# A change to a kernel

A Trainium2 kernel in raw Bass. Each change is traced through the code before it is run; then its result is given, and at the end why.

## The inputs

The reference program's inputs, by name, type and shape:

~~~text
x: float32 [8192, 128]
adj: float32 [8192, 8192]
L0_gnn_gcn_w: float32 [128, 128]
L0_gnn_gcn_b: float32 [128]
L0_gnn_ln_g: float32 [128]
L0_gnn_ln_b: float32 [128]
L0_gnn_w_in: float32 [128, 512]
L0_gnn_conv_w: float32 [256, 4]
L0_gnn_conv_b: float32 [256]
L0_gnn_w_xp: float32 [256, 40]
L0_gnn_w_dt: float32 [8, 256]
L0_gnn_b_dt: float32 [256]
L0_gnn_A_log: float32 [256, 16]
L0_gnn_D_skip: float32 [256]
L0_gnn_w_out: float32 [256, 128]
L0_ffn_W_ih: float32 [512, 128]
L0_ffn_W_hh: float32 [512, 128]
L0_ffn_b_ih: float32 [512]
L0_ffn_b_hh: float32 [512]
L0_ffn_W_lin: float32 [2, 128]
L0_ffn_b_lin: float32 [2]
L0_ffn_fw_att: float32 [1, 128]
L0_ffn_bw_att: float32 [1, 128]
~~~

## The kernel

This version passes the check below. Parts that the changes do not touch are left out, as marked.

~~~python
from contextlib import ExitStack
import numpy as np
import concourse.bass as bass
from concourse import mybir
N = 8192
D = 128
P = 128
CH = 512
NC = N // CH
BLK = N // P
PB = 4
PIECES = BLK // PB
RING = 4
XG = 16
GB = BLK // XG
DIRECT = NC - 3
DI = 256
HV = DI // P
DS = 16
TAPS = 4
HALO = TAPS - 1
DR = 8
BC = 2 * DS
XPW = 3 * BC + DR
SEG = 32
WARM = 32
NSEG = N // SEG
SPC = CH // SEG
HS = NSEG // 2
BG = 2
EPS = 1e-5
TOL = 2.0 ** -21
LN_EXP = "natural_log_exp_and_others"
PARTS = 3
WSIZE = dict(gcn=D, w_in=2 * DI, w_xp=HV * XPW, w_dt=DI, w_out=HV * D, w_ih=4 * D, w_hh=4 * D)
WOFF, _o = {}, 0
for _n, _s in WSIZE.items():
    WOFF[_n] = _o
    _o += _s
WTOT = _o
VSIZE = dict(gcn_b=1, ln_g=1, ln_b=1, conv_b=HV, conv_w=HV * TAPS, b_dt=HV, d_skip=HV, fw=1, bw=1,
             a_log=HV * DS, w_lin=2, b_lin=2, go_ih=2, go_hh=2)
VOFF, _o = {}, 0
for _n, _s in VSIZE.items():
    VOFF[_n] = _o
    _o += _s
VTOT = _o
SHARED = [("gcn", 0, "pre"), ("mean", 1, "pre"), ("var", 2, "pre"), ("out", 3, "post"),
# ... lines 49 to 51 left out
PRE_STEPS = sum(s[2] == "pre" for s in SHARED)
POST_STEPS = sum(s[2] == "post" for s in SHARED)
def shared_index(step, k, pre, post):
    if isinstance(k, int):
        before = PRE_STEPS * (min(k, NC + 1) - 1) + POST_STEPS * max(0, k - 3)
    else:
        before = (PRE_STEPS + POST_STEPS) * k - (PRE_STEPS + 3 * POST_STEPS)
    names = [s[0] for s in SHARED if (pre and s[2] == "pre") or (post and s[2] == "post")]
    return before + names.index(step)
def drains(k):
    return isinstance(k, int) and k >= NC
def planned(k, s, stage):
    late = dict(pre=8, post=3)[stage]
    if not drains(k) or s < late:
        return s
    return None if s == late else s - 1
def wait(eng, sem, value):
    if not (isinstance(value, int) and value <= 0):
        eng.wait_ge(sem, value)
def build(nc, adj_t, x_rows, x_t, weights, vectors, lstm_bias, out_t):
    F32, BF, I32 = mybir.dt.float32, mybir.dt.bfloat16, mybir.dt.int32
    ALU, ACT, AX = mybir.AluOpType, mybir.ActivationFunctionType, mybir.AxisListType
    x1_dram = nc.dram_tensor("x1_scratch", (NC, P, CH), F32, kind="Internal").ap()
    xl_dram = nc.dram_tensor("xl_scratch", (NC, P, CH), F32, kind="Internal").ap()
    ctx = ExitStack()
    with ctx:
        def sb(name, shape, dt=F32):
            return ctx.enter_context(nc.sbuf_tensor(name, shape, dt))
        def sem(name):
            return ctx.enter_context(nc.semaphore(name))
# ... lines 82 to 85 left out
        xls = ring[:, :].rearrange("p (c t) -> p c t", c=NC)
        w_sb = sb("w_sb", [P, WTOT])
        v_sb = sb("v_sb", [P, VTOT])
        sel = sb("sel", [PARTS * BC, BC * P], BF)
        mean_w = sb("mean_w", [P, P])
        ones_w = sb("ones_w", [P, P])
        eps = sb("eps", [P, 1])
        a_neg = sb("a_neg", [P, HV * DS])
        negbw = sb("negbw", [P, 1])
        go_bias = sb("go_bias", [P, 2])
        bc_parts = [sb(f"bc_parts{i}", [PARTS * BC, CH], BF) for i in range(2)]
        bc_mid = sb("bc_mid", [PARTS * BC, CH], BF)
        hstate = sb("hstate", [P, DS * HV])
        bias_in = sb("bias_in", [PARTS * BC, 2 * P])
        bias_mid = sb("bias_mid", [PARTS * BC, P], BF)
        bias_w = sb("bias_w", [PARTS * BC, P], BF)
        flag = sb("flag", [1, 1], I32)
        WORK = 29 * 1024 + 512
        work = sb("work", [P, WORK])
        at = [0]
        def carve(n):
            a = at[0]
            at[0] += n
            assert at[0] <= WORK, at[0]
            return work[:, a:a + n]
        def halves(ap):
            return ap.rearrange("p (h t) -> p h t", h=HV)
# ... lines 113 to 141 left out
        tg_c_half = tg_c.rearrange("p (k b s) -> p b k s", k=2, b=2)
        c_st = tg_c[:, NSEG:2 * NSEG]
        sg = [carve(3 * HS) for _ in range(2)]
# ... lines 145 to 149 left out
        alive = carve(1)
        passes = carve(1)
        wlin = carve(P)
        tie = carve(1)
        bw_total = carve(1)
        fin_all = ring[:, 0:N]
        bias_cols = sel[:, :].rearrange("p (n m) -> p n m", m=P)[:, 0:BG, 0:HS]
        def W(name, lo=0, hi=None):
            o = WOFF[name]
            return w_sb[:, o + lo:o + (WSIZE[name] if hi is None else hi)]
        def V(name, i=0):
            return v_sb[:, VOFF[name] + i:VOFF[name] + i + 1]
        bank = [ctx.enter_context(nc.psum_tensor(f"bank{i}", [P, CH], F32)) for i in range(8)]
        mixed, shared = bank[0], bank[2]
        da = [bank[1][:, :], bank[7][:, :]]
        da_drain = [[xh[:, (4 + HV * i + h) * CH:(5 + HV * i + h) * CH] for h in range(HV)] for i in range(2)]
        y_bank = [bank[0], bank[7]]
        ident = xh[:, CH:CH + P]
        c_sb = [xh[:, (2 + i) * CH:(3 + i) * CH] for i in range(2)]
        b_bank = [bank[3], bank[4]]
        c_bank = [bank[5], bank[6]]
        gates = [[bank[0], bank[1]], [bank[2], bank[3]]]
        count_ps = bank[4]
        l_bank = [bank[5], bank[6]]
        def sems(names):
            return [sem(n) for n in names.split()]
        consts_in, bias_loaded = sems("consts_in bias_loaded")
        consts_ready, sel_ready, init_done, bias_ready = sems("consts_ready sel_ready init_done bias_ready")
        x_in = [sem(f"x_in{i}") for i in range(XG)]
        adj_in = [sem(f"adj_in{i}") for i in range(RING)]
        xt_in = [sem(f"xt_in{i}") for i in range(2)]
        row_sum, row_mean, row_centred, row_sq = sems("row_sum row_mean row_centred row_sq")
        row_var, row_ln, row_rstd, xn_ready = sems("row_var row_ln row_rstd xn_ready")
        adj_used, mixed_copied = sems("adj_used mixed_copied")
# ... lines 184 to 190 left out
        scan_done, state_saved, hc_done, y_added = sems("scan_done state_saved hc_done y_added")
        c_copied, y_summed, ident_ready = sems("c_copied y_summed ident_ready")
        skip_ready, y_skip, y_ready = sems("skip_ready y_skip y_ready")
        x1_stored, psq_ready, prstd_ready = sems("x1_stored psq_ready prstd_ready")
        xl_ready, xl_stored, xls_in = sems("xl_ready xl_stored xls_in")
        lstm_init, guess_ready, gates_ready = sems("lstm_init guess_ready gates_ready")
        sg_ready, ig_fc_ready = sems("sg_ready ig_fc_ready")
        cell_ready, tc_ready, hid_ready = sems("cell_ready tc_ready hid_ready")
        agree_ready, agree_sum, flag_ready = sems("agree_ready agree_sum flag_ready")
        flag_seen, check_step = sems("flag_seen check_step")
        logit_ready, wsel_ready, inc_set, inc_ready = sems("logit_ready wsel_ready inc_set inc_ready")
        carry_ready, h2_ready, fwd_done, inc_bw_ready = sems("carry_ready h2_ready fwd_done inc_bw_ready")
        bwd_done, total_ready, x1_in, out_ready, out_done = sems("bwd_done total_ready x1_in out_ready out_done")
        block = ctx.enter_context(nc.Block())
        def iterations(eng, step):
            def flags(k):
                return k < NC, 1 <= k <= NC, 2 <= k <= NC + 1, 3 <= k <= NC + 2
            for k in range(4):
                step(k, k % 2, *flags(k))
            with eng.Fori(4, NC - 1, 2) as k:
                step(k, 0, True, True, True, True)
                step(k + 1, 1, True, True, True, True)
            for k in range(NC, NC + 3):
                step(k, k % 2, *flags(k))
        def by_chunk(eng, step):
            for c in range(2):
                step(c, c)
            with eng.Fori(2, NC - 1, 2) as c:
                step(c, 0)
                step(c + 1, 1)
        def make_xl(eng, ops, k):
            eng.wait_ge(prstd_ready, k - 2)
            if isinstance(k, int) and k - 3 >= DIRECT:
                dest = xls[:, k - 3, :]
                eng.wait_ge(adj_used, PIECES * NC)
            else:
                dest = xlc
                wait(eng, xl_stored, 16 * (k - 3))
            ops.tensor_tensor(out=dest.rearrange("p (t s) -> p s t", s=SPC), in0=xd.rearrange("p (s t) -> p s t", s=SPC),
                              in1=prs.rearrange("p (s t) -> p s t", s=SPC), op=ALU.mult).then_inc(xl_ready, 1)
        @block.sync
        def _(sp):
            def load_x(g):
                cols = slice(g * GB * D, (g + 1) * GB * D)
                sp.dma_start(xh[:, cols], x_rows[:, cols]).then_inc(x_in[g], 16)
            for g in range(2):
                load_x(g)
            def step(k, par, adj, pre, scan, post):
                if post:
                    wait(sp, x1_stored, 16 * (k - 4))
                    sp.dma_start(xt[1 - par], x_t[k - 3]).then_inc(xt_in[1 - par], 16)
                if adj:
                    for j in range(PIECES):
                        r = j % RING
                        wait(sp, adj_used, PIECES * k + (j - RING + 1))
                        sp.dma_start(ring[:, r * PB * CH:(r + 1) * PB * CH],
                                     adj_t[k, :, j * PB * CH:(j + 1) * PB * CH]).then_inc(adj_in[r], 16)
                        if isinstance(k, int) and k == 0:
                            if j + 2 < XG:
                                load_x(j + 2)
                            if j == PIECES - 1:
                                sp.dma_start(w_sb[:, :], weights).then_inc(consts_in, 16)
                                sp.dma_start(v_sb[:, :], vectors).then_inc(consts_in, 16)
            iterations(sp, step)
            sp.wait_ge(adj_used, PIECES * NC)
            sp.wait_ge(xl_stored, 16 * DIRECT)
            sp.dma_start(xls[:, 0:DIRECT, :], xl_dram[0:DIRECT].rearrange("c p t -> p c t")).then_inc(xls_in, 16)
            sp.wait_ge(x1_stored, 16 * NC)
            sp.wait_ge(xl_ready, NC)
            sp.dma_start(x1_all.rearrange("p (c t) -> p c t", c=NC), x1_dram.rearrange("c p t -> p c t")).then_inc(x1_in, 16)
            for i in range(NC):
                sp.wait_ge(out_ready, i + 1)
                sp.dma_start(out_t[i], fin_all[:, i * CH:(i + 1) * CH]).then_inc(out_done, 16)
            sp.wait_ge(out_done, 16 * NC)
        @block.tensor
        def _(pe):
            def step(k, par, adj, pre, scan, post):
                if isinstance(k, int) and k == 1:
                    pe.wait_ge(consts_in, 32)
                    pe.wait_ge(consts_ready, 1)
                    pe.wait_ge(sel_ready, 4)
                cs = k - 2
                def shared_step(name):
                    i = shared_index(name, k, pre, post)
                    wait(pe, shared_read, i)
                    out = shared[:, :]
                    if name == "gcn":
                        pe.wait_ge(mixed_copied, k)
                        ins = [(W("gcn"), m1)]
                    elif name == "mean":
# ... lines 281 to 304 left out
                    for n, (a, b) in enumerate(ins):
                        last = nc.tensor.matmul(out, a, b, start=(n == 0), stop=(n == len(ins) - 1))
                    last.then_inc(shared_written, 1)
                def spread(bank_, used, ready, row, n):
                    if used is not None:
                        wait(pe, used, DS * cs + (n - 1))
                    nc.tensor.matmul(bank_[n % 2][:, :], sel[:, row * P:(row + 1) * P],
                                     bc_parts[par][:, :], start=True, stop=True).then_inc(ready, 1)
                def spread_c(n):
                    if drains(k) and (cs > NC - 2 or n >= 2):
                        pe.wait_ge(c_copied, DS * (cs - (NC - 2)) + (n - 1))
                        spread(c_bank, None, c_ready, DS + n, n)
                    else:
                        spread(c_bank, hc_done, c_ready, DS + n, n)
                def mid_slot(s):
                    shared_steps(s, 0.5)
                    if scan and s > 0:
                        spread_c(s)
                def state_sum(n, c):
                    if n == 0:
                        pe.wait_ge(mixed_copied, NC)
                        pe.wait_ge(ident_ready, 2)
                        pe.wait_ge(y_skip, k - 2)
                    pe.wait_ge(hc_done, DS * c + n + 1)
                    for h in range(HV):
                        last = nc.tensor.matmul(y_bank[h][:, :], ident, hc[n % 2][:, h, :], start=(n == 0),
                                                stop=(n == DS - 1))
                    last.then_inc(y_summed, 1)
                def shared_steps(s, part):
                    for name, slot, stage in SHARED:
                        now = planned(k, s, stage)
                        if now is not None and slot == now + part and (pre if stage == "pre" else post):
                            shared_step(name)
                for s in range(16):
# ... lines 339 to 347 left out
                    if adj:
# ... lines 349 to 355 left out
                        for b in range(PB):
# ... lines 357 to 360 left out
                            last = nc.tensor.matmul(mixed[:, :], xn[:, j, :], a, start=(j == 0), stop=(j == BLK - 1))
                        last.then_inc(adj_used, 1)
                    else:
                        mid_slot(s)
                        if s < 2 and drains(k - 1):
                            state_sum(DS - 2 + s, cs - 1)
                        if scan and s >= 2:
                            state_sum(s - 2, cs)
            iterations(pe, step)
            pe.wait_ge(bias_ready, 1)
            pe.wait_ge(lstm_init, 2)
            pe.wait_ge(xls_in, 16)
            pass_no = pe.alloc_register("pe_pass")
            go_on = pe.alloc_register("pe_go")
            pe.reg_mov(pass_no, 0)
            pe.reg_mov(go_on, 1)
            def input_part(t, tau_par, b, alone=False):
                g = gates[b][tau_par]
                nc.tensor.matmul(g[:, 0:BG * HS], bias_w[:, :], bias_cols, start=True, stop=False, skip_group_check=True)
                for q in range(4):
                    last = nc.tensor.matmul(g[:, q * HS:(q + 1) * HS], W("w_ih", q * D, (q + 1) * D),
                                     xls[:, b * (NC // 2):(b + 1) * (NC // 2), bass.ds(t * SPC, SPC)],
                                     start=False, stop=alone and q == 3, skip_group_check=True)
                if alone:
                    last.then_inc(gates_ready, 1)
            def hidden_part(t, tau_par, b, done):
                g = gates[b][tau_par]
                wait(pe, hid_ready, done)
                for q in range(4):
                    last = nc.tensor.matmul(g[:, q * HS:(q + 1) * HS], W("w_hh", q * D, (q + 1) * D),
                                            hs[:, t, b * HS:(b + 1) * HS],
                                            start=False, stop=(q == 3), skip_group_check=True)
                last.then_inc(gates_ready, 1)
            def two_steps(t, done, first, last_pair, from_zero=False):
                for e in range(2):
                    for b in range(2):
                        if not (from_zero and e == 0):
                            hidden_part(t + e, e, b, 0 if first and e == 0 else done + 2 * (t + e) + (b - 1))
                        if not (last_pair and e == 1):
                            input_part(t + e + 1, 1 - e, b)
            def run_steps(begin, done, from_zero=False):
                for b in range(2):
                    if from_zero and b == 1:
                        pe.wait_ge(xl_ready, NC)
                    input_part(begin, 0, b, from_zero)
                two_steps(begin, done, True, False, from_zero)
                with pe.Fori(begin + 2, SEG - 3, 2) as t:
                    two_steps(t, done, False, False)
                two_steps(SEG - 2, done, False, True)
            run_steps(SEG - WARM, -2 * (SEG - WARM), from_zero=True)
            pe.wait_ge(guess_ready, 1)
            with pe.While(lambda: pe.snap(go_on)):
                pn = pe.snap(pass_no)
                run_steps(0, 2 * SEG * pn + 2 * WARM)
                pe.wait_ge(agree_ready, pn + 1)
                nc.tensor.matmul(count_ps[:, 0:1], ones_w[:, :], agree, start=True, stop=True).then_inc(agree_sum, 1)
                pe.wait_ge(flag_ready, pn + 1)
                pe.sem_inc(flag_seen, 1)
# ... lines 419 to 421 left out
            def chunk(i, q):
                wait(pe, wsel_ready, i - 1)
                nc.tensor.matmul(l_bank[q][:, :], wlin, hs[:, 1:SEG + 1, bass.ds(i * SPC, SPC)],
                                 start=True, stop=True).then_inc(logit_ready, 1)
            by_chunk(pe, chunk)
        @block.scalar
        def _(act):
            act.dma_start(bias_in[0:4, :], lstm_bias).then_inc(bias_loaded, 16)
            act.dma_start(bias_in[32:36, :], lstm_bias).then_inc(bias_loaded, 16)
            act.dma_start(bias_in[64:68, :], lstm_bias).then_inc(bias_loaded, 16)
            act.preload_act_table_set(LN_EXP)
            act.wait_ge(consts_ready, 1)
            for g in range(XG):
                blk = slice(GB * g, GB * g + GB)
                act.wait_ge(row_centred, g + 1)
                if g:
# ... lines 438 to 440 left out
                nc.scalar.activation(stat[:, 2, blk], stat[:, 1, blk], ACT.Ln,
                                     bias=eps[:, :], scale=1.0 / D).then_inc(row_ln, 1)
                act.wait_ge(row_ln, g + 1)
                nc.scalar.activation(stat[:, 3, blk], stat[:, 2, blk], ACT.Exp,
                                     scale=-0.5).then_inc(row_rstd, 1)
            act.wait_ge(consts_in, 32)
            o = VOFF["a_log"]
            nc.scalar.activation(a_neg[:, :], v_sb[:, o:o + HV * DS], ACT.Exp).then_inc(init_done, 1)
            def step(k, par, adj, pre, scan, post):
                cs, q = k - 2, 1 - par
                def written(name):
                    act.wait_ge(shared_written, shared_index(name, k, pre, post) + 1)
# ... lines 453 to 510 left out
                def post_part(s):
# ... lines 512 to 521 left out
                    if s == 7:
                        written("pvar")
                        nc.scalar.activation(prs, shared[:, :], ACT.Ln, bias=eps[:, :]).then_inc(shared_read, 1)
                        act.wait_ge(shared_read, shared_index("pvar", k, pre, post) + 1)
                        nc.scalar.activation(prs, prs, ACT.Exp, scale=-0.5).then_inc(prstd_ready, 1)
                    if s == 12:
                        if not (isinstance(k, int) and k - 3 >= DIRECT):
                            act.wait_ge(xl_ready, k - 2)
                            act.dma_start(xl_dram[k - 3], xlc).then_inc(xl_stored, 16)
                def copy_c(n):
                    act.wait_ge(c_ready, DS * cs + n + 1)
                    act.wait_ge(adj_used, PIECES * NC)
                    act.wait_ge(hc_done, DS * cs + (n - 1))
                    nc.scalar.activation(c_sb[n % 2], c_bank[n % 2][:, :], ACT.Copy).then_inc(c_copied, 1)
                for s in range(16):
                    if scan and drains(k) and s >= 1:
                        copy_c(s - 1)
                    if pre and s == 0:
                        act.wait_ge(adj_used, PIECES * k)
                        nc.scalar.activation(m1, mixed[:, :], ACT.Copy).then_inc(mixed_copied, 1)
                    if scan:
                        if s == 0:
                            act.wait_ge(dt_ready, cs + 1)
                        for h in range(HV):
                            if drains(k):
                                act.wait_ge(scan_done, HV * DS * cs + (HV * (s - 2) + h + 1))
                            else:
# ... lines 549 to 554 left out
                        post_part(planned(k, s, "post"))
                if scan and drains(k):
                    copy_c(DS - 1)
            iterations(act, step)
            act.preload_act_table_set("sigmoid_and_others")
            act.wait_ge(lstm_init, 2)
            act.wait_ge(bias_ready, 2)
            pass_no = act.alloc_register("act_pass")
            go_on = act.alloc_register("act_go")
            act.reg_mov(pass_no, 0)
            act.reg_mov(go_on, 1)
            def run_steps(begin, base):
                with act.Fori(begin, SEG - 1, 2) as t:
                    for e in range(2):
                        for b in range(2):
                            done = base + 2 * t + (2 * e + b + 1)
                            g = gates[b][e]
                            act.wait_ge(gates_ready, done)
                            nc.scalar.activation(tg_c_half[:, b, 0, :], g[:, 2 * HS:3 * HS], ACT.Tanh, bias=go_bias[:, 0:1])
                            nc.scalar.activation(sg[b][:, 0:2 * HS], g[:, 0:2 * HS], ACT.Sigmoid).then_inc(sg_ready, 1)
                            nc.scalar.activation(sg[b][:, 2 * HS:3 * HS], g[:, 3 * HS:4 * HS], ACT.Sigmoid,
                                                 bias=go_bias[:, 1:2])
                            act.wait_ge(cell_ready, done)
                            nc.scalar.activation(tc[b], c_st[:, b * HS:(b + 1) * HS], ACT.Tanh).then_inc(tc_ready, 1)
            run_steps(SEG - WARM, -2 * (SEG - WARM))
            with act.While(lambda: act.snap(go_on)):
                pn = act.snap(pass_no)
                run_steps(0, 2 * SEG * pn + 2 * WARM)
# ... lines 583 to 586 left out
            def scaled_sum(i, q):
                act.wait_ge(inc_ready, i + 1)
                wait(act, bwd_done, i - 1)
                nc.scalar.activation(inc_bw[q], inc[q][:, 1:CH + 1], ACT.Copy, scale=negbw[:, :]).then_inc(inc_bw_ready, 1)
            def chunk(i, q):
                wait(act, fwd_done, i - 1)
                nc.scalar.activation(h2[q].rearrange("p (s t) -> p t s", s=SPC),
                                     hs[:, 1:SEG + 1, bass.ds(i * SPC, SPC)], ACT.Copy, scale=2.0).then_inc(h2_ready, 1)
                if not (isinstance(i, int) and i == 0):
                    scaled_sum(i - 1, 1 - q)
# ... lines 597 to 600 left out
        def _(pool):
            nc.gpsimd.memset(sel[:, :], 0.0).then_inc(sel_ready, 1)
            view = sel[:, :].rearrange("p (n m) -> p n m", m=P)
            for g in range(PARTS):
                pool.wait_ge(sel_ready, g + 1)
                nc.gpsimd.affine_select(out=view, in_=view, compare_op=ALU.not_equal, fill=1.0, base=-BC * g,
                                        pattern=[[-1, BC], [0, P]], channel_multiplier=1).then_inc(sel_ready, 1)
            pool.wait_ge(consts_in, 32)
            def step(k, par, adj, pre, scan, post):
                cs, q = k - 2, 1 - par
                def pre_part(s):
                    if drains(k):
                        return
                    if s == 12:
                        pool.wait_ge(log_dt, k)
                        pool.wait_ge(rem_dt, k)
                        nc.gpsimd.tensor_tensor(out=wb, in0=wd, in1=wb, op=ALU.subtract).then_inc(sum_dt, 1)
                    if s == 13:
                        pool.wait_ge(sum_dt, k)
                        pool.wait_ge(pos_dt, HV * k)
                        nc.gpsimd.tensor_tensor(out=dt[q], in0=wa, in1=wb, op=ALU.add).then_inc(dt_ready, 1)
                    if s == 14:
                        pool.wait_ge(dt_ready, k)
                        nc.gpsimd.tensor_tensor(out=dtu[q], in0=dt[q], in1=u[q], op=ALU.mult).then_inc(dtu_ready, 1)
                def post_part(s):
                    if s == 0 and not drains(k):
                        pool.wait_ge(y_added, (DS - 1) * (k - 2))
                        pool.wait_ge(skip_ready, k - 2)
                        nc.gpsimd.tensor_tensor(out=yv, in0=yv, in1=acc, op=ALU.add).then_inc(y_skip, 1)
                        pool.wait_ge(y_skip, k - 2)
                        pool.wait_ge(sz_ready, k - 2)
                        nc.gpsimd.tensor_tensor(out=yv, in0=yv, in1=sz[q], op=ALU.mult).then_inc(y_ready, 1)
                    if s == 8 and not (isinstance(k, int) and k == NC + 2):
                        make_xl(pool, nc.gpsimd, k)
                def add(n):
                    pool.wait_ge(hc_done, DS * cs + n + 1)
                    if n > 1:
                        pool.wait_ge(y_added, (DS - 1) * cs + (n - 1))
                    nc.gpsimd.tensor_tensor(out=acc, in0=hc[0] if n == 1 else acc, in1=hc[n % 2],
                                            op=ALU.add).then_inc(y_added, 1)
                def make_hc(n):
                    pool.wait_ge(c_copied, DS * (cs - (NC - 2)) + n + 1)
                    pool.wait_ge(scan_done, HV * DS * cs + HV * (n + 1))
                    if n < 2:
                        pool.wait_ge(y_added, (DS - 1) * (NC - 2))
                    wait(pool, y_summed, DS * (cs - (NC - 2)) + (n - 1))
                    nc.gpsimd.tensor_tensor(out=hc[n % 2], in0=hb[n % 2],
                                            in1=c_sb[n % 2].unsqueeze(1).broadcast_to([P, HV, CH]),
                                            op=ALU.mult).then_inc(hc_done, 1)
                if drains(k) and k == NC:
                    pool.wait_ge(adj_used, PIECES * NC)
                    nc.gpsimd.memset(ident, 0.0).then_inc(ident_ready, 1)
                    pool.wait_ge(ident_ready, 1)
                    nc.gpsimd.affine_select(out=ident, in_=ident, compare_op=ALU.not_equal, fill=1.0, base=0,
                                            pattern=[[-1, P]], channel_multiplier=1).then_inc(ident_ready, 1)
                for s in range(16):
                    if post and s == 0:
                        post_part(s)
                    if scan and drains(k):
                        make_hc(s)
                    elif scan and s >= 2:
                        add(s - 1)
                    if pre:
                        pre_part(s)
                    if post and s > 0:
                        post_part(planned(k, s, "post"))
                if scan and not drains(k):
                    add(DS - 1)
            iterations(pool, step)
            def chunk(i, q):
                o = fin_all[:, bass.ds(i * CH, CH)]
                pool.wait_ge(fwd_done, i + 1)
                pool.wait_ge(inc_bw_ready, i + 1)
                nc.gpsimd.tensor_tensor(out=o, in0=inc_bw[q], in1=o, op=ALU.add).then_inc(bwd_done, 1)
            by_chunk(pool, chunk)
        @block.vector
        def _(dve):
# ... lines 678 to 682 left out
            def blocks(g):
                return slice(GB * g, GB * g + GB)
            def spread(k, g):
                return stat[:, k, blocks(g)].unsqueeze(2).broadcast_to([P, GB, D])
            def centre(g):
                dve.wait_ge(x_in[g], 16)
                nc.vector.reduce_sum(stat[:, 0, blocks(g)], xn[:, blocks(g), :], axis=AX.X).then_inc(row_sum, 1)
                dve.wait_ge(row_sum, g + 1)
                nc.vector.tensor_scalar(stat[:, 0, blocks(g)], stat[:, 0, blocks(g)], 1.0 / D, None, ALU.mult).then_inc(row_mean, 1)
                dve.wait_ge(row_mean, g + 1)
                nc.vector.tensor_tensor(out=xn[:, blocks(g), :], in0=xn[:, blocks(g), :], in1=spread(0, g),
                                        op=ALU.subtract).then_inc(row_centred, 1)
            centre(0)
            for g in range(XG):
                dve.wait_ge(row_sq, g + 1)
                nc.vector.reduce_sum(stat[:, 1, blocks(g)], sq_rows, axis=AX.X).then_inc(row_var, 1)
                if 0 < g < XG - 1:
                    centre(g + 1)
                dve.wait_ge(row_rstd, g + 1)
                nc.vector.tensor_tensor(out=xn[:, blocks(g), :], in0=xn[:, blocks(g), :], in1=spread(3, g),
                                        op=ALU.mult).then_inc(xn_ready, 1)
                if g == 0:
                    centre(1)
            dve.wait_ge(init_done, 1)
            nc.vector.tensor_scalar(a_neg[:, :], a_neg[:, :], -1.0, None, ALU.mult).then_inc(init_done, 1)
            nc.vector.tensor_scalar(negbw[:, :], V("bw"), -1.0, None, ALU.mult)
            nc.vector.memset(bias_w[:, :], 0.0).then_inc(bias_ready, 1)
            dve.wait_ge(bias_loaded, 48)
            n = [0]
            def link(ins):
                n[0] += 1
                ins.then_inc(check_step, 1)
                dve.wait_ge(check_step, n[0])
            for i in range(2):
                nc.vector.tensor_tensor(out=go_bias[:, i:i + 1], in0=V("go_ih", i), in1=V("go_hh", i), op=ALU.add)
            full, tail = bias_in[:, 0:P], bias_in[:, P:2 * P]
            for i in range(PARTS):
                r = slice(32 * i, 32 * i + 4)
                link(nc.vector.tensor_tensor(out=full[r], in0=full[r], in1=tail[r], op=ALU.add))
                link(nc.vector.tensor_copy(bias_mid[r, :], full[r]))
                for _ in range(i):
                    link(nc.vector.tensor_tensor(out=full[r], in0=full[r], in1=bias_mid[r, :], op=ALU.subtract))
                    link(nc.vector.tensor_copy(bias_mid[r, :], full[r]))
                if i == 0:
                    dve.wait_ge(bias_ready, 1)
                link(nc.vector.tensor_copy(bias_w[r, :], bias_mid[r, :]))
            dve.sem_inc(bias_ready, 1)
            def step(k, par, adj, pre, scan, post):
                cs, q = k - 2, 1 - par
                def written(name):
                    dve.wait_ge(shared_written, shared_index(name, k, pre, post) + 1)
                def side_part(slot):
                    s, t = planned(k, slot, "pre"), planned(k, slot, "post")
# ... lines 736 to 740 left out
                    if pre and s == 1:
                        written("mean")
                        nc.vector.tensor_tensor(out=ht, in0=ht, in1=shared[:, :], op=ALU.subtract).then_inc(shared_read, 1)
                    if post and t == 3:
                        written("out")
# ... lines 746 to 804 left out
                def both(ap):
                    return ap[:, :].unsqueeze(1).broadcast_to([P, HV, CH])
                def make_dbu(n):
                    dve.wait_ge(b_ready, DS * cs + n + 1)
                    wait(dve, scan_done, HV * (DS * cs + n - 1) if isinstance(cs, int) else HV * DS * cs + HV * (n - 1))
                    nc.vector.tensor_tensor(out=dbu[n % 2], in0=dtu[par], in1=both(b_bank[n % 2]),
                                            op=ALU.mult).then_inc(dbu_done, 1)
                def make_hc(n):
                    dve.wait_ge(c_ready, DS * cs + n + 1)
                    dve.wait_ge(scan_done, HV * DS * cs + HV * (n + 1))
                    wait(dve, y_added, (DS - 1) * cs + (max(n - 2, 1) if n >= 2 else n - 1))
                    nc.vector.tensor_tensor(out=hc[n % 2], in0=hb[n % 2], in1=both(c_bank[n % 2]),
                                            op=ALU.mult).then_inc(hc_done, 1)
                    save_state(n)
                def save_state(n):
                    nc.vector.tensor_copy(hstate[:, HV * n:HV * n + HV], hb[n % 2][:, :, CH - 1]).then_inc(state_saved, 1)
                def after_scan(n):
                    if drains(k):
                        dve.wait_ge(scan_done, HV * DS * cs + HV * (n + 1))
                        save_state(n)
                    else:
                        make_hc(n)
# ... lines 827 to 834 left out
                    nc.vector.tensor_tensor(out=tie, in0=V("b_lin", 0), in1=V("b_lin", 1), op=ALU.subtract)
                    nc.vector.memset(c_st, 0.0).then_inc(lstm_init, 1)
                    dve.wait_ge(lstm_init, 1)
                    nc.vector.tensor_tensor(out=wlin, in0=V("w_lin", 1).broadcast_to([P, P]),
                                            in1=V("w_lin", 0).broadcast_to([P, P]), op=ALU.subtract).then_inc(lstm_init, 1)
# ... lines 840 to 871 left out
            def run_steps(begin, base):
                with dve.Fori(begin, SEG) as t:
                    for b in range(2):
                        seg = slice(b * HS, (b + 1) * HS)
                        done = base + 2 * t + (b + 1)
                        dve.wait_ge(sg_ready, done)
                        nc.vector.tensor_tensor(out=ig_fc[b].rearrange("p (k s) -> p k s", k=2),
                                                in0=sg[b][:, 0:2 * HS].rearrange("p (k s) -> p k s", k=2),
                                                in1=tg_c_half[:, b], op=ALU.mult).then_inc(ig_fc_ready, 1)
                        dve.wait_ge(ig_fc_ready, done)
                        nc.vector.tensor_tensor(out=c_st[:, seg], in0=ig_fc[b][:, 0:HS], in1=ig_fc[b][:, HS:2 * HS],
                                                op=ALU.add).then_inc(cell_ready, 1)
                        dve.wait_ge(tc_ready, done)
                        nc.vector.tensor_tensor(out=hs[:, t + 1, seg], in0=sg[b][:, 2 * HS:3 * HS], in1=tc[b],
                                                op=ALU.mult).then_inc(hid_ready, 1)
# ... lines 887 to 893 left out
            with dve.While(lambda: dve.snap(go_on)):
# ... lines 895 to 898 left out
                def then(ins):
                    k[0] += 1
                    ins.then_inc(check_step, 1)
                    dve.wait_ge(check_step, base + k[0])
                dve.wait_ge(hid_ready, 2 * SEG * pn + 2 * (WARM + SEG))
                E = NSEG - 1
# ... lines 905 to 946 left out
            def add_forward(i, q):
                dve.wait_ge(h2_ready, i + 1)
                dve.wait_ge(carry_ready, i + 1)
                dve.wait_ge(inc_ready, i + 1)
                nc.vector.scalar_tensor_tensor(out=fin_all[:, bass.ds(i * CH, CH)], in0=inc[q][:, 0:CH], scalar=V("fw"),
                                               in1=h2[q], op0=ALU.mult, op1=ALU.add).then_inc(fwd_done, 1)
# ... lines 953 to 958 left out
            for i in range(NC):
                o = fin_all[:, i * CH:(i + 1) * CH]
                dve.wait_ge(bwd_done, i + 1)
                nc.vector.scalar_tensor_tensor(out=o, in0=o, scalar=bw_total, in1=x1_all[:, i * CH:(i + 1) * CH],
                                               op0=ALU.add, op1=ALU.add).then_inc(out_ready, 1)
_INS = ["adj_t", "x_rows", "x_t", "weights", "vectors", "lstm_bias"]
def kernel(**inputs):
    import concourse.bacc as bacc
    from concourse.bass_utils import run_bass_kernel_spmd
    a = {k: np.asarray(v) for k, v in inputs.items()}
    g, f = "L0_gnn_", "L0_ffn_"
    x, adj = a["x"], a["adj"]
    def gate_rows(b):
        return b.reshape(4, D)
    def by_half(v):
        v = v.reshape(HV, P, -1)
        return np.concatenate([v[h] for h in range(HV)], axis=1)
    w_xp = a[g + "w_xp"]
    w_xp = np.concatenate([w_xp[:, DR:]] * PARTS + [w_xp[:, :DR]], axis=1)
    w_dt = np.zeros((P, DI), np.float32)
    w_dt[PARTS * BC:XPW] = a[g + "w_dt"]
    weights = np.concatenate([a[g + "gcn_w"], a[g + "w_in"], by_half(w_xp), w_dt, by_half(a[g + "w_out"]),
                              a[f + "W_ih"].T, a[f + "W_hh"].T], axis=1)
    def col(v):
        return v.reshape(P, 1)
    vectors = np.concatenate([col(a[g + "gcn_b"]), col(a[g + "ln_g"]), col(a[g + "ln_b"]), by_half(a[g + "conv_b"]),
                              by_half(a[g + "conv_w"]), by_half(a[g + "b_dt"]), by_half(a[g + "D_skip"]),
                              col(a[f + "fw_att"]), col(a[f + "bw_att"]), by_half(a[g + "A_log"]),
                              a[f + "W_lin"].T, np.broadcast_to(a[f + "b_lin"], (P, 2)),
                              gate_rows(a[f + "b_ih"])[2:].T, gate_rows(a[f + "b_hh"])[2:].T], axis=1)
    arrays = dict(
        adj_t=adj.reshape(NC, CH, P, BLK).transpose(0, 2, 3, 1).reshape(NC, P, BLK * CH),
        x_rows=x.reshape(P, BLK * D),
        x_t=x.reshape(NC, CH, D).transpose(0, 2, 1),
        weights=weights, vectors=vectors,
        lstm_bias=np.concatenate([gate_rows(a[f + "b_ih"]), gate_rows(a[f + "b_hh"])], axis=1),
    )
    arrays = {k: np.ascontiguousarray(v) for k, v in arrays.items()}
    nc = bacc.Bacc("TRN2", target_bir_lowering=False, num_devices=1)
    args = [nc.dram_tensor(n, arrays[n].shape, mybir.dt.from_np(arrays[n].dtype), kind="ExternalInput").ap() for n in _INS]
    out = nc.dram_tensor("out_t", (NC, P, CH), mybir.dt.float32, kind="ExternalOutput").ap()
    build(nc, *args, out)
# ... lines 1001 to 1003 left out
~~~

## The check

Each version is built for the chip and then run in the instruction-level simulator with its race detector on. The run must end, and the outputs must be finite and agree with the reference within bounds. A version can fail by a data race, a semaphore race, a deadlock, NaN or inf, wrong values, a read of memory that it has not written, or a refusal by the build. The simulator fills memory that was never written with NaN and refuses most reads of bytes that still belong to an earlier tile.

## Change 1, to the kernel above

~~~diff
--- before.py
+++ after.py
@@ -39,7 +39,7 @@
     _o += _s
 WTOT = _o
 VSIZE = dict(gcn_b=1, ln_g=1, ln_b=1, conv_b=HV, conv_w=HV * TAPS, b_dt=HV, d_skip=HV, fw=1, bw=1,
-             a_log=HV * DS, w_lin=2, b_lin=2, go_ih=2, go_hh=2)
+             a_log=HV * DS, w_lin=2, b_lin=2)
 VOFF, _o = {}, 0
 for _n, _s in VSIZE.items():
     VOFF[_n] = _o
@@ -92,15 +92,14 @@
         eps = sb("eps", [P, 1])
         a_neg = sb("a_neg", [P, HV * DS])
         negbw = sb("negbw", [P, 1])
-        go_bias = sb("go_bias", [P, 2])
         bc_parts = [sb(f"bc_parts{i}", [PARTS * BC, CH], BF) for i in range(2)]
         bc_mid = sb("bc_mid", [PARTS * BC, CH], BF)
         hstate = sb("hstate", [P, DS * HV])
-        bias_in = sb("bias_in", [PARTS * BC, 2 * P])
-        bias_mid = sb("bias_mid", [PARTS * BC, P], BF)
-        bias_w = sb("bias_w", [PARTS * BC, P], BF)
+        bias_rows = sb("bias_rows", [2, 4 * D])
+        first_row = sb("first_row", [2, P])
+        less_first = sb("less_first", [P, P])
         flag = sb("flag", [1, 1], I32)
-        WORK = 29 * 1024 + 512
+        WORK = 29 * 1024
         work = sb("work", [P, WORK])
         at = [0]
         def carve(n):
@@ -153,7 +152,6 @@
         tie = carve(1)
         bw_total = carve(1)
         fin_all = ring[:, 0:N]
-        bias_cols = sel[:, :].rearrange("p (n m) -> p n m", m=P)[:, 0:BG, 0:HS]
         def W(name, lo=0, hi=None):
             o = WOFF[name]
             return w_sb[:, o + lo:o + (WSIZE[name] if hi is None else hi)]
@@ -174,7 +172,8 @@
         def sems(names):
             return [sem(n) for n in names.split()]
         consts_in, bias_loaded = sems("consts_in bias_loaded")
-        consts_ready, sel_ready, init_done, bias_ready = sems("consts_ready sel_ready init_done bias_ready")
+        consts_ready, sel_ready, init_done, fold_ready = sems("consts_ready sel_ready init_done fold_ready")
+        folded, w_ih_ready, xl_one = sems("folded w_ih_ready xl_one")
         x_in = [sem(f"x_in{i}") for i in range(XG)]
         adj_in = [sem(f"adj_in{i}") for i in range(RING)]
         xt_in = [sem(f"xt_in{i}") for i in range(2)]
@@ -194,7 +193,7 @@
         x1_stored, psq_ready, prstd_ready = sems("x1_stored psq_ready prstd_ready")
         xl_ready, xl_stored, xls_in = sems("xl_ready xl_stored xls_in")
         lstm_init, guess_ready, gates_ready = sems("lstm_init guess_ready gates_ready")
-        sg_ready, ig_fc_ready = sems("sg_ready ig_fc_ready")
+        out_gate_ready, sg_ready, ig_fc_ready = sems("out_gate_ready sg_ready ig_fc_ready")
         cell_ready, tc_ready, hid_ready = sems("cell_ready tc_ready hid_ready")
         agree_ready, agree_sum, flag_ready = sems("agree_ready agree_sum flag_ready")
         flag_seen, check_step = sems("flag_seen check_step")
@@ -228,6 +227,9 @@
                 wait(eng, xl_stored, 16 * (k - 3))
             ops.tensor_tensor(out=dest.rearrange("p (t s) -> p s t", s=SPC), in0=xd.rearrange("p (s t) -> p s t", s=SPC),
                               in1=prs.rearrange("p (s t) -> p s t", s=SPC), op=ALU.mult).then_inc(xl_ready, 1)
+            if isinstance(k, int) and k - 3 >= DIRECT:
+                eng.wait_ge(xl_ready, k - 2)
+                ops.memset(xls[0:1, k - 3, :], 1.0).then_inc(xl_one, 1)
         @block.sync
         def _(sp):
             def load_x(g):
@@ -264,7 +266,15 @@
             sp.wait_ge(out_done, 16 * NC)
         @block.tensor
         def _(pe):
+            def fold_bias():
+                pe.wait_ge(mixed_copied, NC)
+                pe.wait_ge(fold_ready, 6)
+                pe.wait_ge(bias_loaded, 16)
+                nc.tensor.matmul(mixed[:, :], less_first[:, :], W("w_ih"), start=True, stop=False)
+                nc.tensor.matmul(mixed[:, :], first_row[:, :], bias_rows[:, :], start=False, stop=True).then_inc(folded, 1)
             def step(k, par, adj, pre, scan, post):
+                if isinstance(k, int) and k == NC:
+                    fold_bias()
                 if isinstance(k, int) and k == 1:
                     pe.wait_ge(consts_in, 32)
                     pe.wait_ge(consts_ready, 1)
@@ -322,7 +332,7 @@
                         spread_c(s)
                 def state_sum(n, c):
                     if n == 0:
-                        pe.wait_ge(mixed_copied, NC)
+                        pe.wait_ge(w_ih_ready, 1)
                         pe.wait_ge(ident_ready, 2)
                         pe.wait_ge(y_skip, k - 2)
                     pe.wait_ge(hc_done, DS * c + n + 1)
@@ -367,22 +377,24 @@
                         if scan and s >= 2:
                             state_sum(s - 2, cs)
             iterations(pe, step)
-            pe.wait_ge(bias_ready, 1)
             pe.wait_ge(lstm_init, 2)
+            pe.wait_ge(w_ih_ready, 1)
             pe.wait_ge(xls_in, 16)
+            pe.wait_ge(xl_one, 1)
             pass_no = pe.alloc_register("pe_pass")
             go_on = pe.alloc_register("pe_go")
             pe.reg_mov(pass_no, 0)
             pe.reg_mov(go_on, 1)
             def input_part(t, tau_par, b, alone=False):
                 g = gates[b][tau_par]
-                nc.tensor.matmul(g[:, 0:BG * HS], bias_w[:, :], bias_cols, start=True, stop=False, skip_group_check=True)
                 for q in range(4):
                     last = nc.tensor.matmul(g[:, q * HS:(q + 1) * HS], W("w_ih", q * D, (q + 1) * D),
                                      xls[:, b * (NC // 2):(b + 1) * (NC // 2), bass.ds(t * SPC, SPC)],
-                                     start=False, stop=alone and q == 3, skip_group_check=True)
+                                     start=(q == 0), stop=alone and q == 3, skip_group_check=True)
+                    if alone and q == 2:
+                        last.then_inc(gates_ready, 1)
                 if alone:
-                    last.then_inc(gates_ready, 1)
+                    last.then_inc(out_gate_ready, 1)
             def hidden_part(t, tau_par, b, done):
                 g = gates[b][tau_par]
                 wait(pe, hid_ready, done)
@@ -390,7 +402,9 @@
                     last = nc.tensor.matmul(g[:, q * HS:(q + 1) * HS], W("w_hh", q * D, (q + 1) * D),
                                             hs[:, t, b * HS:(b + 1) * HS],
                                             start=False, stop=(q == 3), skip_group_check=True)
-                last.then_inc(gates_ready, 1)
+                    if q == 2:
+                        last.then_inc(gates_ready, 1)
+                last.then_inc(out_gate_ready, 1)
             def two_steps(t, done, first, last_pair, from_zero=False):
                 for e in range(2):
                     for b in range(2):
@@ -401,7 +415,7 @@
             def run_steps(begin, done, from_zero=False):
                 for b in range(2):
                     if from_zero and b == 1:
-                        pe.wait_ge(xl_ready, NC)
+                        pe.wait_ge(xl_one, 1 + NC - DIRECT)
                     input_part(begin, 0, b, from_zero)
                 two_steps(begin, done, True, False, from_zero)
                 with pe.Fori(begin + 2, SEG - 3, 2) as t:
@@ -426,9 +440,7 @@
             by_chunk(pe, chunk)
         @block.scalar
         def _(act):
-            act.dma_start(bias_in[0:4, :], lstm_bias).then_inc(bias_loaded, 16)
-            act.dma_start(bias_in[32:36, :], lstm_bias).then_inc(bias_loaded, 16)
-            act.dma_start(bias_in[64:68, :], lstm_bias).then_inc(bias_loaded, 16)
+            act.dma_start(bias_rows[:, :], lstm_bias).then_inc(bias_loaded, 16)
             act.preload_act_table_set(LN_EXP)
             act.wait_ge(consts_ready, 1)
             for g in range(XG):
@@ -539,6 +551,9 @@
                     if pre and s == 0:
                         act.wait_ge(adj_used, PIECES * k)
                         nc.scalar.activation(m1, mixed[:, :], ACT.Copy).then_inc(mixed_copied, 1)
+                    if isinstance(k, int) and k == NC and s == 0:
+                        act.wait_ge(folded, 1)
+                        nc.scalar.activation(W("w_ih"), mixed[:, :], ACT.Copy).then_inc(w_ih_ready, 1)
                     if scan:
                         if s == 0:
                             act.wait_ge(dt_ready, cs + 1)
@@ -558,7 +573,6 @@
             iterations(act, step)
             act.preload_act_table_set("sigmoid_and_others")
             act.wait_ge(lstm_init, 2)
-            act.wait_ge(bias_ready, 2)
             pass_no = act.alloc_register("act_pass")
             go_on = act.alloc_register("act_go")
             act.reg_mov(pass_no, 0)
@@ -570,10 +584,10 @@
                             done = base + 2 * t + (2 * e + b + 1)
                             g = gates[b][e]
                             act.wait_ge(gates_ready, done)
-                            nc.scalar.activation(tg_c_half[:, b, 0, :], g[:, 2 * HS:3 * HS], ACT.Tanh, bias=go_bias[:, 0:1])
+                            nc.scalar.activation(tg_c_half[:, b, 0, :], g[:, 2 * HS:3 * HS], ACT.Tanh)
                             nc.scalar.activation(sg[b][:, 0:2 * HS], g[:, 0:2 * HS], ACT.Sigmoid).then_inc(sg_ready, 1)
-                            nc.scalar.activation(sg[b][:, 2 * HS:3 * HS], g[:, 3 * HS:4 * HS], ACT.Sigmoid,
-                                                 bias=go_bias[:, 1:2])
+                            act.wait_ge(out_gate_ready, done)
+                            nc.scalar.activation(sg[b][:, 2 * HS:3 * HS], g[:, 3 * HS:4 * HS], ACT.Sigmoid)
                             act.wait_ge(cell_ready, done)
                             nc.scalar.activation(tc[b], c_st[:, b * HS:(b + 1) * HS], ACT.Tanh).then_inc(tc_ready, 1)
             run_steps(SEG - WARM, -2 * (SEG - WARM))
@@ -605,6 +619,16 @@
                 pool.wait_ge(sel_ready, g + 1)
                 nc.gpsimd.affine_select(out=view, in_=view, compare_op=ALU.not_equal, fill=1.0, base=-BC * g,
                                         pattern=[[-1, BC], [0, P]], channel_multiplier=1).then_inc(sel_ready, 1)
+            nc.gpsimd.memset(first_row[:, :], 0.0).then_inc(fold_ready, 1)
+            nc.gpsimd.memset(less_first[:, :], 0.0).then_inc(fold_ready, 1)
+            pool.wait_ge(fold_ready, 2)
+            nc.gpsimd.memset(first_row[:, 0:1], 1.0).then_inc(fold_ready, 1)
+            nc.gpsimd.affine_select(out=less_first[:, :], in_=less_first[:, :], compare_op=ALU.not_equal, fill=1.0, base=0,
+                                    pattern=[[-1, P]], channel_multiplier=1).then_inc(fold_ready, 1)
+            pool.wait_ge(fold_ready, 4)
+            nc.gpsimd.memset(less_first[0:1, :], -1.0).then_inc(fold_ready, 1)
+            pool.wait_ge(fold_ready, 5)
+            nc.gpsimd.memset(less_first[:, 0:1], 0.0).then_inc(fold_ready, 1)
             pool.wait_ge(consts_in, 32)
             def step(k, par, adj, pre, scan, post):
                 cs, q = k - 2, 1 - par
@@ -647,6 +671,9 @@
                     nc.gpsimd.tensor_tensor(out=hc[n % 2], in0=hb[n % 2],
                                             in1=c_sb[n % 2].unsqueeze(1).broadcast_to([P, HV, CH]),
                                             op=ALU.mult).then_inc(hc_done, 1)
+                if isinstance(k, int) and k == NC + 1:
+                    pool.wait_ge(xls_in, 16)
+                    nc.gpsimd.memset(xls[0:1, 0:DIRECT, :], 1.0).then_inc(xl_one, 1)
                 if drains(k) and k == NC:
                     pool.wait_ge(adj_used, PIECES * NC)
                     nc.gpsimd.memset(ident, 0.0).then_inc(ident_ready, 1)
@@ -706,27 +733,11 @@
             dve.wait_ge(init_done, 1)
             nc.vector.tensor_scalar(a_neg[:, :], a_neg[:, :], -1.0, None, ALU.mult).then_inc(init_done, 1)
             nc.vector.tensor_scalar(negbw[:, :], V("bw"), -1.0, None, ALU.mult)
-            nc.vector.memset(bias_w[:, :], 0.0).then_inc(bias_ready, 1)
-            dve.wait_ge(bias_loaded, 48)
             n = [0]
             def link(ins):
                 n[0] += 1
                 ins.then_inc(check_step, 1)
                 dve.wait_ge(check_step, n[0])
-            for i in range(2):
-                nc.vector.tensor_tensor(out=go_bias[:, i:i + 1], in0=V("go_ih", i), in1=V("go_hh", i), op=ALU.add)
-            full, tail = bias_in[:, 0:P], bias_in[:, P:2 * P]
-            for i in range(PARTS):
-                r = slice(32 * i, 32 * i + 4)
-                link(nc.vector.tensor_tensor(out=full[r], in0=full[r], in1=tail[r], op=ALU.add))
-                link(nc.vector.tensor_copy(bias_mid[r, :], full[r]))
-                for _ in range(i):
-                    link(nc.vector.tensor_tensor(out=full[r], in0=full[r], in1=bias_mid[r, :], op=ALU.subtract))
-                    link(nc.vector.tensor_copy(bias_mid[r, :], full[r]))
-                if i == 0:
-                    dve.wait_ge(bias_ready, 1)
-                link(nc.vector.tensor_copy(bias_w[r, :], bias_mid[r, :]))
-            dve.sem_inc(bias_ready, 1)
             def step(k, par, adj, pre, scan, post):
                 cs, q = k - 2, 1 - par
                 def written(name):
@@ -968,8 +979,6 @@
     a = {k: np.asarray(v) for k, v in inputs.items()}
     g, f = "L0_gnn_", "L0_ffn_"
     x, adj = a["x"], a["adj"]
-    def gate_rows(b):
-        return b.reshape(4, D)
     def by_half(v):
         v = v.reshape(HV, P, -1)
         return np.concatenate([v[h] for h in range(HV)], axis=1)
@@ -984,14 +993,13 @@
     vectors = np.concatenate([col(a[g + "gcn_b"]), col(a[g + "ln_g"]), col(a[g + "ln_b"]), by_half(a[g + "conv_b"]),
                               by_half(a[g + "conv_w"]), by_half(a[g + "b_dt"]), by_half(a[g + "D_skip"]),
                               col(a[f + "fw_att"]), col(a[f + "bw_att"]), by_half(a[g + "A_log"]),
-                              a[f + "W_lin"].T, np.broadcast_to(a[f + "b_lin"], (P, 2)),
-                              gate_rows(a[f + "b_ih"])[2:].T, gate_rows(a[f + "b_hh"])[2:].T], axis=1)
+                              a[f + "W_lin"].T, np.broadcast_to(a[f + "b_lin"], (P, 2))], axis=1)
     arrays = dict(
         adj_t=adj.reshape(NC, CH, P, BLK).transpose(0, 2, 3, 1).reshape(NC, P, BLK * CH),
         x_rows=x.reshape(P, BLK * D),
         x_t=x.reshape(NC, CH, D).transpose(0, 2, 1),
         weights=weights, vectors=vectors,
-        lstm_bias=np.concatenate([gate_rows(a[f + "b_ih"]), gate_rows(a[f + "b_hh"])], axis=1),
+        lstm_bias=np.stack([a[f + "b_ih"], a[f + "b_hh"]]),
     )
     arrays = {k: np.ascontiguousarray(v) for k, v in arrays.items()}
     nc = bacc.Bacc("TRN2", target_bir_lowering=False, num_devices=1)
~~~

### Trace

1. The hunks, in order.
- `VSIZE` loses `go_ih` and `go_hh`, so `v_sb` shrinks by 4 columns.
- `go_bias`, `bias_in`, `bias_mid` and `bias_w` are removed. `bias_rows` [2,512], `first_row` [2,128] and `less_first` [128,128] are added. `WORK` drops from 30208 to 29696.
- `bias_cols` is removed.
- Semaphores: `bias_ready` is removed; `fold_ready`, `folded`, `w_ih_ready`, `xl_one` and `out_gate_ready` are added.
- `make_xl`: for direct chunks, a memset of `xls[0:1, k-3, :]` to 1.0 increments `xl_one`.
- PE `fold_bias` at k = NC: two matmuls into `mixed` (bank 0), incrementing `folded`.
- `state_sum` waits on `w_ih_ready` instead of `mixed_copied`.
- The PE waits before the LSTM change. `input_part` loses the bias matmul and gets `start=(q == 0)`. `gates_ready` moves to q = 2 and `out_gate_ready` is incremented at q = 3.
- `run_steps` waits on `xl_one >= 1 + NC - DIRECT`.
- ACT: one bias DMA, a copy of `mixed` into `W("w_ih")`, biases dropped, and a new wait on `out_gate_ready`.
- Pool builds `first_row` and `less_first`, and memsets row 0 of `xls[:, 0:13]` at k = 17.
- The DVE bias block is removed, and the host arrays are reshaped.

2. Space. The new tensors add 2048 + 512 + 512 = 3072 bytes per partition. Removed are 1024 + 256 + 256 + 8 + 16 bytes, and 2048 from `work`, 3608 in all. The total falls. `assert at[0] <= WORK` depends on carves in lines left out, so the sum cannot be formed.

3. Arithmetic of the fold. The matmul gives out[m] = sum over k of `less_first[k,m]` · W[k]. With row 0 = -1, the diagonal 1 and column 0 = 0, row m ≥ 1 becomes W[m] − W[0] and row 0 becomes 0. `first_row` has 1 in column 0 of both partitions, so row 0 receives b_ih + b_hh. With x0 replaced by 1, the result equals W·x + b exactly when the features of `xl` sum to zero. `xl = xd * prs`, and the writer of `xd` is in lines left out. Shapes: 128×128 against 128×512, and 2×128 against 2×512, into one fp32 bank. Both are legal sizes.

4. `fold_ready`. Two memsets give 2, and Pool waits for 2. The next two give 4, and Pool waits for 4. Then 5, a wait for 5, then 6. PE waits for 6. Every wait equals the full count issued so far, so no partial sum can meet it.

5. Bank 0 at k = 16. PE waits `mixed_copied >= 16`. ACT increments at `pre and s == 0` for k = 1..16, after `adj_used >= PIECES*16`, which PE reached at k = 15. The sixteenth copy therefore needs nothing from PE at k = 16, and the fold overwrites bank 0 only after it is read. ACT then waits on `folded` and copies into `W("w_ih")`, whose reader, the first fold matmul, precedes the incrementing one. The Trainium skill, "PSUM — Partial Sum Buffer", states that matmuls start and complete in program order. `state_sum(0)` writes `y_bank[0]` = bank 0 after `w_ih_ready >= 1`. No cycle arises: `fold_ready`, `bias_loaded` and `consts_in` (waited on at k = 1) are long met.

6. `xl_one`, by hand. DIRECT = 13, so direct chunks are 13, 14 and 15 at k = 16, 17 and 18. Pool calls `make_xl` at `planned(k, s, "post") == 8` for k = 16 and 17; k = 18 is excluded on Pool, and its caller is in lines left out. Pool order:
- k = 16: wait `xl_ready >= 14`, memset chunk 13, `xl_one` = 1.
- k = 17, top: wait `xls_in >= 16`, memset chunks 0..12, `xl_one` = 2.
- k = 17: memset chunk 14, `xl_one` = 3.
- k = 18: chunk 15, `xl_one` = 4.
The total 4 equals `1 + NC - DIRECT`, so the wait before b = 1 covers all four.

7. Does `pe.wait_ge(xl_one, 1)` cover the reads of b = 0? `input_part(0, 0, 0, True)` reads `xls[:, 0:8, 0:16]`, partition 0 included, and those bytes are written by the second increment. The value 1 is met by the chunk 13 memset at k = 16. `xls_in >= 16` orders PE after the DMA, not after the memset. An indirect order remains to be tested. PE at k = 17 runs `state_sum(s-2, 15)`, which waits on `hc_done >= 16*15 + n + 1`. Those increments come from Pool `make_hc` at k = 17, issued after the memset. Between them Pool waits on `c_copied`, `scan_done`, `y_added` and `y_summed`, and never on `xl_one`. The Trainium skill, "GPSIMD Engine Reference", states that an instruction completes when all eight cores are done and that each core takes its share in turn. So on the chip the memset has very probably landed once `hc_done` moves. No printed PE wait on `xl_one` names this memset's increment before the reads of b = 0; what order there is comes through `hc_done`. The passing code waits explicitly even between its own Pool memset and the `affine_select` that follows it (`pool.wait_ge(ident_ready, 1)`). The wait for 1 does not name the increment it needs: either the chunk 13 memset or the chunk 0..12 memset can supply it, since the second is gated by `xls_in` and not by the first.

8. Deadlock around `xls_in`. Pool at k = 17 needs the SP load, which needs `adj_used` = 512 and `xl_stored >= 208`. ACT stores chunk 12 at k = 15. All of these are met earlier, so this closes.

9. PSUM flags. `start=(q == 0)` clears the bank's bits. Gates q = 1..3 overwrite cleared columns 128..511, and `hidden_part` accumulates on set bits. The values are right, and the bank holds a single first matmul per step.

10. The split signal on bank `g`. `gates_ready` now fires after q = 2, while q = 3 is still to write columns 384..511 of the same bank on all 128 partitions. First trip: t = 0, e = 0, b = 0, `done` = 1, `g` = bank 0. PE issues q = 0..3 with `alone`, and `gates_ready` becomes 1 at q = 2. ACT passes `act.wait_ge(gates_ready, done)` and reads `g[:, 256:384]` with Tanh and `g[:, 0:256]` with Sigmoid. `act.wait_ge(out_gate_ready, done)` stands only after these two reads. Nothing on PE holds q = 3 back, and nothing on ACT holds the reads until q = 3 ends. The Trainium skill, "PSUM — Partial Sum Buffer", states that a TensorE write and a ScalarE read on one bank and quadrant collide even at disjoint columns, and that guarding must be by bank. The same pair recurs at every step: `done` = 2 in bank 2, `done` = 3 in bank 1 through `hidden_part`, up to `done` = 64 in bank 3. This is an unordered PE write and ACT read of one bank.

11. Remaining places. `out_gate_ready` gets one increment per step, like `gates_ready`, so the counts match. Reuse of a bank by `input_part(t+1)` follows `hid_ready`, which comes after `tc_ready` and thus after ACT's last read in its FIFO. The removed `bias_ready` waits guarded only removed tensors. `link` no longer counts the bias steps, and `base` for `check_step` is in lines left out.

12. Weighing. Step 10 is an unordered bank conflict present on every schedule from the first LSTM step. Step 7 comes slightly earlier in program order. It would show either as a semaphore race on `xl_one` or as a data race on `xls` row 0, but Pool's per-core order may cover it. Steps 2, 3 and 11 rest on unseen lines and carry no weight. The certain fault ranks first, and one form of the possible fault is of the same kind. The forecast is a data race, most likely the PSUM bank conflict on `gates`.

Verdict before the run: it fails with a data race (chance of passing: 14 in 100).

### Result

The version failed with a data race.

~~~text
PsumBankConflict: PSUM bank conflict (core 0): Activation READ(bank0) and the earlier PE WRITE(bank0) both use PSUM bank 0, partitions 0-31, and nothing orders them: the earlier instruction is PE instruction #1846 and engine Activation is only synchronized with PE instructions through #1845.
Prior Instruction I-1915 :  PE Matmult out=[dt.float32@bank0_set+384:[[512, 128], [1, 128]]] in=[dt.float32@ring_set:[[8192, 128], [512, 8], [1, 16]], dt.float32@w_sb_set+1744:[[2384, 128], [1, 128]]] start_tensor_calc=False stop_tensor_calc=True tile_size=(128, 128) tile_position=(0, 0)  update:S[out_gate_ready]++1
Current Instruction I-3553 : ACT Activation wait:S[gates_ready]>=R[Activation_tmp_3550] out=[dt.float32@work_set+18704:[[29696, 128], [1, 128]]] in=[dt.float32@bank0_set+256:[[512, 128], [1, 128]], 0, 1, 0] func=ActivationFunctionType.Tanh 
~~~

## Trying a fix

Step 10. Its unguarded q = 3 write is PE #1846 (`bank0_set+384`, `out_gate_ready`); ACT is synchronized only through #1845, yet Tanh reads `bank0_set+256`. Both waits must precede Tanh, covering `input_part`, `hidden_part` and both Sigmoids in all four banks; PE's signals can stay.

~~~diff
--- before.py
+++ after.py
@@ -585,7 +585,7 @@
                             g = gates[b][e]
                             act.wait_ge(gates_ready, done)
+                            act.wait_ge(out_gate_ready, done)
                             nc.scalar.activation(tg_c_half[:, b, 0, :], g[:, 2 * HS:3 * HS], ACT.Tanh)
                             nc.scalar.activation(sg[b][:, 0:2 * HS], g[:, 0:2 * HS], ACT.Sigmoid).then_inc(sg_ready, 1)
-                            act.wait_ge(out_gate_ready, done)
                             nc.scalar.activation(sg[b][:, 2 * HS:3 * HS], g[:, 3 * HS:4 * HS], ACT.Sigmoid)
                             act.wait_ge(cell_ready, done)
~~~

`out_gate_ready` reaches `done` only when q = 3 of that step has completed, so all three gate reads follow all writes to the bank. Each semaphore still gets one increment per step, and PE needs nothing from the delayed reads before issuing q = 3, so no deadlock arises. No space changes. What remains is whatever the first fault hid: the weak `xl_one` wait, the folded bias's accuracy, and the left-out `check_step` base. A pass is likely. Chance of passing: 83 in 100.

The patched version passed the check.

The run confirms the order on `out_gate_ready`; the patched version was not run on a chip. It cures the fault but gives up the early start of Tanh and the first Sigmoid. "Both waits must precede Tanh" is false: `out_gate_ready` at `done` implies `gates_ready` at `done`. A separate bank for q = 3, whose first matmul there would need `start=True`, could keep the overlap. The `check_step` doubt was a guess at left-out lines.

## Why change 1 failed

The deciding rule is the one cited in step 10: a TensorE write and a ScalarE read in one bank and quadrant collide even at disjoint columns. Before the change `gates_ready` stood on the last matmul, `q == 3`, and protected these reads. A run on a chip could go wrong: by the same page, an overlap in time raises `PSUM_COLLISION`, status 1004, and colliding reads mostly return wrong data (not run).

The trace in hindsight. Step 10 decided it. Step 8 is false in "`adj_used` = 512": `PIECES * NC` is 16 × 16 = 256, with `BLK` = 64 and `PB` = 4; its conclusion stands. Step 7 is false in saying that either memset can supply the first `xl_one` increment: both stand in Pool's queue and write partition 0 only, and the chunk 13 memset at k = 16 comes first, so the value 1 is its increment, as the step itself says earlier.

The patched version's pass settles, for the simulator, the doubts of steps 2, 3 and 11 (`WORK`, the zero-sum fold, `check_step`), which rested on left-out lines. Step 6 took the fourth `xl_one` increment from an unprinted caller. Step 7's suspicion of `pe.wait_ge(xl_one, 1)`, a line the patch leaves as it was, drew no report in either version; on the chip it is not run.

To carry over. When a change moves a PE semaphore increment to an earlier matmul so that a reader starts sooner, list the matmuls issued after that increment and check that each one that writes the bank and quadrant the reader touches is ordered against the read by some other wait, on either engine; disjoint columns do not separate them.
